# A change to a kernel

A Trainium2 kernel in raw Bass. Each change is traced through the code before it is run; then its result is given, and at the end why.

## The inputs

From the reference program:

~~~python
kernel_name = 'mk_adaln_d1_jaxref_r8_70c74a'
_drawn_inputs = setup_inputs
def setup_inputs(seed: int=0):
    np.random.seed(seed)
    _w = jnp.asarray
    def _L0_attn_setup():
        import math
        import jax, jax.numpy as jnp
        import numpy as np
        HEADS = 16
        key = jax.random.key(seed)
        k1, k2, k3, k4, k5 = jax.random.split(key, 5)
        B, S, D = (2, 256, 128)
        return {'x': jax.random.normal(k1, (B, S, D), dtype=jnp.float32), 'Wqkv': jax.random.normal(k2, (3 * D, D), dtype=jnp.float32) * (1.0 / math.sqrt(D)), 'bqkv': jax.random.normal(k3, (3 * D,), dtype=jnp.float32) * 0.02, 'Wo': jax.random.normal(k4, (D, D), dtype=jnp.float32) * (1.0 / math.sqrt(D)), 'bo': jax.random.normal(k5, (D,), dtype=jnp.float32) * 0.02}
    _L0_attn_in = _L0_attn_setup()
    def _L0_ffn_setup():
        import jax, jax.numpy as jnp
        import numpy as np
        K_TOP = 2
        key = jax.random.key(seed)
        k1, k2, k3 = jax.random.split(key, 3)
        B, S, H, E = (4, 256, 128, 8)
        hidden_states = jax.random.normal(k1, (B, S, H), dtype=jnp.float32)
        router_w = jax.random.normal(k2, (E, H), dtype=jnp.float32) * 0.02
        expert_weights = jax.random.normal(k3, (E, H, H), dtype=jnp.float32) * 0.02
        return {'hidden_states': hidden_states, 'router_w': router_w, 'expert_weights': expert_weights}
    _L0_ffn_in = _L0_ffn_setup()
    _L0_c = _w((lambda *s: np.random.randn(*s).astype(np.float32) * 0.05)(4, 128))
    _L0_wmod = _w((lambda *s: np.random.randn(*s).astype(np.float32) * 0.05)(128, 6 * 128) * 128 ** (-0.5))
    _d = {'L0_attn_x': _L0_attn_in['x'], 'L0_attn_Wqkv': _L0_attn_in['Wqkv'], 'L0_attn_bqkv': _L0_attn_in['bqkv'], 'L0_attn_Wo': _L0_attn_in['Wo'], 'L0_attn_bo': _L0_attn_in['bo'], 'L0_ffn_router_w': _L0_ffn_in['router_w'], 'L0_ffn_expert_weights': _L0_ffn_in['expert_weights'], 'L0_c': _L0_c, 'L0_wmod': _L0_wmod}
    _x0 = _d['L0_attn_x']
    _d['L0_attn_x'] = jax.random.normal(jax.random.fold_in(jax.random.key(seed), 1), (4, 1024, 128), dtype=_x0.dtype)
    del _x0
    return _d
def setup_inputs(seed=0):
    import zlib
    import numpy as np
    out = dict(_drawn_inputs(seed))
    spreads = {}
    factors = {'L0_attn_bqkv': 26.499, 'L0_attn_bo': 8.0}
    for name, (base, spread) in spreads.items():
        noise = np.random.default_rng([zlib.crc32(name.encode()), seed]).standard_normal(out[name].shape)
        drawn = base * np.exp(spread * noise) if base else spread * noise
        out[name] = jnp.asarray(drawn.astype(out[name].dtype))
    for name, factor in factors.items():
        out[name] = (out[name] * factor).astype(out[name].dtype)
    return out
~~~

## The kernel

This version passes the check below. Parts that the changes do not touch are left out, as marked.

~~~python
from contextlib import ExitStack
import concourse.bass as bass
from concourse import mybir
ALU = mybir.AluOpType
ACT = mybir.ActivationFunctionType
AX = mybir.AxisListType
F32 = mybir.dt.float32
F32R = mybir.dt.float32r
U32 = mybir.dt.uint32
I32 = mybir.dt.int32
P = 128
HEADS = 16
# ... lines 13 to 19 left out
def reached(eng, sem, count):
    if not isinstance(count, int) or count > 0:
        eng.wait_ge(sem, count)
# ... lines 23 to 27 left out
def spread(ap, axis, n):
    ap = ap.unsqueeze(axis)
    shape = list(ap.shape)
    shape[axis] = n
    return ap.broadcast_to(shape)
def adaln_block(nc, x, Wqkv, bqkv, Wo, bo, router_w, expert_w, c, wmod, out):
    B, S, D = x.shape
    hd = D // HEADS
    J = HEADS
    R = S // HEADS
    G = P // R
    T = B * S // P
    TB = S // P
    NE = router_w.shape[0]
    TOK = R * J
    KT = TOK // P
    HALF = TOK // 2
    JH = J // 2
# ... lines 46 to 48 left out
    PIECES = ((0, 2), (2, 4), (4, 6), (6, 8))
# ... lines 50 to 55 left out
    with ExitStack() as ctx:
        def sb(name, shape, dt=F32):
            return ctx.enter_context(nc.sbuf_tensor(name, shape, dt))
        def sem(name):
            return ctx.enter_context(nc.semaphore(name))
        x_all = sb("x_all", [P, T, D])
        out_all = sb("out_all", [P, T, D])
        ident = sb("ident", [P, P])
# ... lines 64 to 118 left out
        attn = sb("attn", [P, 8, R])
# ... lines 120 to 122 left out
        valsT = sb("valsT", [P, P])
# ... lines 124 to 126 left out
        moments2 = sb("moments2", [P, 2])
        var_eps2 = sb("var_eps2", [P, 1])
        rstd2 = sb("rstd2", [P, 1])
# ... lines 130 to 136 left out
        router_p = sb("router_p", [P, NE])
# ... lines 138 to 143 left out
        pair_w = sb("pair_w", [P, 2])
        pair_pw = sb("pair_pw", [P, 2])
        bias_w = sb("bias_w", [P, 1])
        coef0 = sb("coef0", [P, NE])
        coef1 = sb("coef1", [P, NE])
        coef = sb("coef", [P, NE])
        weighted = sb("weighted", [P, 2, NE, D])
# ... lines 151 to 159 stand in the diff
        ps_side = ctx.enter_context(nc.psum_tensor("ps_side", [P, 512], F32))
        x_first, x_early, x_rest, c_loaded, wmod_loaded, w_loaded, bqkv_loaded, small_loaded, experts_loaded = (
# ... lines 162 to 168 stand in the diff
        dve_consts = sem("dve_consts")
        setup_dve, setup_pe, setup_act, bv_ready = sem("setup_dve"), sem("setup_pe"), sem("setup_act"), sem("bv_ready")
        experts_are_gated = sem("experts_are_gated")
        names = """
            stats1_done moments1_done var1_done rstd1_done xhat_done xhatT_done hT_done qk_ps_done v_ps_done
            qkT_done qk_hi_done qk_parts_done values_done
            squares_done norms_done norm_max_done normT_done norm_top_done bounded_done
            attn_saved sums_inv_done valsT_done attn_proj_done x_gated_done x1_done
            stats2_done moments2_done var2_done rstd2_done x1hat_done x1hatT_done h2T_done logits_done
# ... lines 178 to 184 stand in the diff
        probs_ready = [[sem(f"probs_ready_{k}_{g}") for g in range(G)] for k in range(KT)]
        pv_done = [sem(f"pv_done_{k}") for k in range(KT)]
        experts_done = [sem(f"experts_done_{n}") for n in range(4)]
        weighted_done = [sem(f"weighted_done_{n}") for n in range(4)]
        M_PE, M_DVE = G * KT + 1, G * KT + 3 + 2 * G
        m_scores, m_taken = sem("m_scores"), sem("m_taken")
        def tiles(eng, tile):
# ... lines 192 to 199 left out
        def slot(k, g):
            return 2 if g == 0 else k % 2
        def plus(eng, t, n):
            return t + n if isinstance(t, int) else eng.snap(t + n)
        def times(eng, t, n):
            return t * n if isinstance(t, int) else eng.to_reg(t * n)
        def batch_of(eng, t):
# ... lines 207 to 215 stand in the diff
            reached(eng, q_loaded, loaded_before)
            for h in range(2):
                rows = qk_parts[h * R:(h + 1) * R, 0].bitcast(F32).rearrange("p a (g r) -> p a g r", g=G)
                for place, a in enumerate((0, 1, 0)):
                    if 3 * h + place not in copies:
                        continue
                    eng.dma_start(q_scr[h, :, place].rearrange("g p r -> p g r"), rows[:, a]).then_inc(q_written, 16)
        def read_q(eng, n1, parity, stacks=range(4)):
            q_count, scores_before = times(eng, n1, 96), times(eng, plus(eng, n1, -2), 1)
            reached(eng, scores_ready[KT - 1][G - 1], scores_before)
            reached(eng, q_written, q_count)
            for g in range(G):
# ... lines 228 to 234 left out
        def store(eng, y1, y):
# ... lines 236 to 238 left out
            if isinstance(y, int):
                eng.dma_start(dst, src).then_inc(out_stored, 16)
            else:
                eng.dma_start(dst.rearrange("t p d -> p t d"), src).then_inc(out_stored, 16)
        def write_attn(eng, w1, rows):
            loaded_before = times(eng, plus(eng, w1, -1), 32)
            reached(eng, ev["attn_saved"], w1)
            reached(eng, a_loaded, loaded_before)
            for n in rows:
                g, h, q = n // 2, n % 2, 32 * n
                eng.dma_start(a_scr[8 * h:8 * h + 8, :, g, :].rearrange("j m r -> m j r"), attn[q:q + hd + 1]).then_inc(a_written, 16)
        block = ctx.enter_context(nc.Block())
        @block.sync
        def _(sp):
            sp.dma_start(c_in[:], c).then_inc(c_loaded, 16)
            sp.dma_start(wmod_in[:, 0:2 * D], wmod[:, 0:2 * D]).then_inc(wmod_loaded, 16)
            sp.dma_start(x_all[:, 0:1, :], x_tiles[:, 0:1, :]).then_inc(x_first, 16)
            sp.dma_start(wqkv_in[:], Wqkv.rearrange("(k p) i -> p k i", p=P)).then_inc(w_loaded, 16)
            bias_parts = bqkv.rearrange("(h i c d o) -> c h d i o", h=2, c=3, d=hd, o=1)
            for h in range(2):
                sp.dma_start(bqk_cols[h * R:(h + 1) * R, 0:1], bias_parts[0, h], allow_slow_non_contiguous=True).then_inc(bias_cols_loaded, 16)
            sp.dma_start(bqk_cols[:, 1:2], bqkv.rearrange("(j c d o) -> c d j o", c=3, d=hd, o=1)[1],
                         allow_slow_non_contiguous=True).then_inc(bias_cols_loaded, 16)
            sp.dma_start(bqkv_rows[:], bqkv.partition_broadcast(P)).then_inc(bqkv_loaded, 16)
            sp.dma_start(x_all[:, 1:4, :], x_tiles[:, 1:4, :]).then_inc(x_early, 16)
            sp.dma_start(wmod_in[:, 2 * D:6 * D], wmod[:, 2 * D:6 * D]).then_inc(wmod_loaded, 16)
            sp.dma_start(wo_in[:], Wo).then_inc(small_loaded, 16)
            sp.dma_start(router_in[:], router_w).then_inc(small_loaded, 16)
            sp.dma_start(bo_rows[:], bo.partition_broadcast(P)).then_inc(small_loaded, 16)
            def write_k(n1):
# ... lines 269 to 272 left out
                for g in range(G):
                    sp.dma_start(k_scr[g].rearrange("a p r -> p a r"), src[:, :, g * R:(g + 1) * R]).then_inc(k_written, 16)
            def read_k(n1, parity):
# ... lines 276 to 278 left out
                for g in range(G):
                    rows = k_scr[g].rearrange("a (d j) r -> (a d) (j r)", d=hd)
                    for h in range(2):
                        p0 = 64 * g + 32 * h
                        sp.dma_start(key_stack[p0:p0 + 32, parity].bitcast(F32).rearrange("p j r -> p (j r)"),
                                     spread(rows, 1, 2)).then_inc(k_loaded, 16)
            def prologue():
# ... lines 286 to 289 left out
                sp.dma_start(experts_in[:], expert_w.rearrange("e h o -> h e o")).then_inc(experts_loaded, 16)
# ... lines 291 to 293 left out
            def read_attn(w1):
                vals_before = times(sp, plus(sp, w1, -1), 1)
                written = times(sp, w1, 64)
                reached(sp, a_written, written)
                reached(sp, ev["valsT_done"], vals_before)
                rows = a_scr.rearrange("j m g r -> j m (g r)")
                sp.dma_start(sums[:], rows[:, hd:hd + 1].broadcast_to([J, hd, P])).then_inc(a_loaded, 16)
                sp.dma_start(attnT[:], rows[:, 0:hd]).then_inc(a_loaded, 16)
            def tile(t, parity, before, after):
                if before:
                    read_attn(t)
                if after >= 2:
                    n1 = plus(sp, t, 3)
                    write_k(n1)
                    write_q(sp, n1)
                    read_k(n1, parity)
                    read_q(sp, n1, parity)
# ... lines 311 to 318 stand in the diff
        @block.gpsimd
        def _(pool):
            g = nc.gpsimd
            g.memset(ident[:], 0.0).then_inc(ident0, 1)
            pool.wait_ge(ident0, 1)
            g.affine_select(out=ident[:], in_=ident[:], compare_op=ALU.not_equal, fill=1.0, base=0,
                            pattern=[[-1, P]], channel_multiplier=1).then_inc(ident_ready, 1)
            for e in range(NE):
# ... lines 327 to 330 left out
            def rstd(u1, stats, var_eps, out_, done_in, done_var, done_out):
                reached_apart(pool, ev[done_in], u1, x_rest, 16)
                g.tensor_scalar(var_eps[:], stats[:, 1:2], EPS, 1.0, ALU.add, ALU.mult).then_inc(ev[done_var], 1)
                reached(pool, ev[done_var], u1)
                g.tensor_tensor(out_[:], var_eps[:], minus_half[:], ALU.pow).then_inc(ev[done_out], 1)
            def squares_of_tile(u1):
                reached(pool, ev["qkT_done"], u1)
                flat, src = squares[:].rearrange("p c t -> p (c t)"), qkT[:].rearrange("p c t -> p (c t)")
                g.tensor_tensor(flat, src, src, ALU.mult).then_inc(ev["squares_done"], 1)
# ... lines 340 to 344 left out
            def gated_x(y, y1):
# ... lines 346 to 352 left out
                g.tensor_tensor(dst, src, bias, ALU.add).then_inc(ev["x_gated_done"], 1)
            def router_tail(y1):
                reached_apart(pool, ev["pair_w_done"], y1, x_rest, 16)
                g.tensor_scalar(coef0[:], expert_ids[:], top_idf[:, 0:1], pair_w[:, 0:1], ALU.is_equal, ALU.mult)\
                    .then_inc(ev["coef0_done"], 1)
                g.tensor_scalar(coef1[:], expert_ids[:], top_idf[:, 1:2], pair_w[:, 1:2], ALU.is_equal, ALU.mult)\
                    .then_inc(ev["coef1_done"], 1)
            def router_coef(y1):
# ... lines 361 to 364 left out
                g.tensor_tensor(coef[:], coef0[:], coef1[:], ALU.add).then_inc(ev["coef_done"], 1)
            def mix_eight(y1, ring):
                reached(pool, weighted_done[2], y1)
                reached(pool, weighted_done[3], y1)
                g.tensor_tensor(mix4[:], weighted[:, ring, 0:4, :], weighted[:, ring, 4:8, :], ALU.add).then_inc(ev["mix4_done"], 1)
                reached(pool, ev["mix4_done"], y1)
                g.tensor_tensor(mix2[:], mix4[:, 0:2, :], mix4[:, 2:4, :], ALU.add).then_inc(ev["mix2_done"], 1)
            def mix_two(y, y1, ring):
                reached(pool, ev["mix2_done"], y1)
                g.tensor_tensor(mixed[:], mix2[:, 0, :], mix2[:, 1, :], ALU.add).then_inc(ev["mixed_done"], 1)
                reached(pool, ev["mixed_done"], y1)
                reached(pool, ev["base_done"], y1)
                if isinstance(y, int):
                    g.tensor_tensor(out_all[:, y, :], base[:, ring, :], mixed[:], ALU.add).then_inc(ev["out_done"], 1)
                else:
                    g.tensor_tensor(out_all[:, bass.ds(y, 1), :], base[:, ring:ring + 1, :],
                                    mixed[:].rearrange("p (a d) -> p a d", a=1), ALU.add).then_inc(ev["out_done"], 1)
            def tile(t, parity, before, after, past=0):
# ... lines 383 to 395 left out
                if past < 4 <= before:
                    mix_two(plus(pool, t, -4), plus(pool, t, -3), parity)
# ... lines 398 to 401 left out
            rstd(1, moments1, var_eps1, rstd1, "moments1_done", "var1_done", "rstd1_done")
            squares_of_tile(1)
            for n1 in (2, 3):
                rstd(n1, moments1, var_eps1, rstd1, "moments1_done", "var1_done", "rstd1_done")
            squares_of_tile(2)
            tiles(pool, body)
            router_tail(T - 2)
# ... lines 409 to 423 stand in the diff
            nc.scalar.activation(c_exp[:], cT[:], ACT.Exp, scale=-1.0).then_inc(setup_act, 1)
            def router(y1):
                reached(act, ev["logits0_done"], y1)
                nc.scalar.activation(router_exp[:], logits0[:], ACT.Exp).then_inc(ev["router_exp_done"], 1)
            def tile(t, parity, before, after):
                t1 = plus(act, t, 1)
                for k in range(KT):
                    for g in range(G):
                        reached(act, scores_ready[k][g], t1)
                        reached(act, pv_done[(k - RING) % KT], t if k < RING else t1)
                        nc.scalar.activation(probs[:, k % RING, g, :], ps_scores[:, slot(k, g), :], ACT.Exp, scale=SCALE)\
                            .then_inc(probs_ready[k][g], 1)
                        if before and 5 <= k * G + g < 9:
                            write_attn(act, t, (k * G + g - 5,))
                        if after == 0 and k == KT - 1 and g == 0:
                            router(t - 1)
                    if k == 0 and before >= 3:
                        router(plus(act, t, -2))
                    if k == 3 and before == 0:
                        read_q(act, 2, 1)
                if before == 4:
                    store(act, plus(act, t, -3), plus(act, t, -4))
# ... lines 446 to 479 stand in the diff
        @block.tensor
        def _(pe):
            def keep_warm(n, dst=ps_scores[:, 0, 0:P]):
                for _ in range(n):
                    nc.tensor.matmul(dst, ident[:], ident[:], start=True, stop=True)
            def modulation(chunk):
                return nc.tensor.matmul(ps_attn[:, chunk * B:(chunk + 1) * B], wmod_in[:, chunk * D:(chunk + 1) * D],
                                        siluT[:], start=True, stop=True)
            def setup_first():
                pe.wait_ge(ident_ready, 1)
                keep_warm(2)
                pe.wait_ge(c_loaded, 16)
                nc.tensor.transpose(ps_attn[:, 0:B], c_in[:], ident[0:B, 0:B]).then_inc(setup_pe, 1)
                keep_warm(2)
                pe.wait_ge(w_loaded, 16)
                for k in range(3):
                    mm = nc.tensor.transpose(ps_scores[:, 2, k * P:(k + 1) * P], wqkv_in[:, k, :], ident[:])
                mm.then_inc(setup_pe, 1)
# ... lines 498 to 502 left out
            def setup_columns():
# ... lines 504 to 509 left out
                nc.tensor.transpose(ps_attn[:, 2 * P:3 * P], wo_in[:], ident[:]).then_inc(setup_pe, 1)
            def setup_gates(k):
                pe.wait_ge(setup_dve, SETUP_COLUMNS)
                for b in range(B):
                    mm = nc.tensor.matmul(ps_side[:, b * D:(b + 1) * D], gate_cols[:, k * B + b:k * B + b + 1].broadcast_to([P, P]),
                                          ident[:], start=True, stop=True)
                mm.then_inc(setup_pe, 1)
            def a_transpose(z1):
                reached(pe, ev["xhat_done"], z1)
                nc.tensor.transpose(ps_side[:, 0:P], xhat[:], ident[:]).then_inc(ev["xhatT_done"], 1)
            def a_project_qk(n1, ring):
                reached(pe, ev["hT_done"], n1)
                for c in range(2):
                    mm = nc.tensor.matmul(ps_side[:, c * P:(c + 1) * P], wqkT[:, c, :], hT[:, ring, :], start=True, stop=True)
                mm.then_inc(ev["qk_ps_done"], 1)
            def a_project_v(u1, ring, col):
                for n in range(G):
                    for odd in range(2):
                        mm = nc.tensor.matmul(ps_side[odd * R:(odd + 1) * R, col + n * R:col + (n + 1) * R],
                                              hT[:, ring, n * R:(n + 1) * R], wvT[:, odd].rearrange("p k d -> p (k d)"),
                                              start=True, stop=True)
                mm.then_inc(ev["v_ps_done"], 1)
            def a_norms(ps, n1):
                reached(pe, ev["squares_done"], n1)
                for n in range(2):
                    mm = nc.tensor.matmul(ps[:, n * J:(n + 1) * J], squares[:, n, :], head_sum[:, n, :], start=True, stop=True)
                mm.then_inc(ev["norms_done"], 1)
            def a_normT(ps, u1):
                reached(pe, ev["norm_max_done"], u1)
                nc.tensor.matmul(ps, norm_max[:].broadcast_to([P, P]), ident_r[:], start=True, stop=True).then_inc(ev["normT_done"], 1)
            def exact_maxima(t, parity):
# ... lines 541 to 543 left out
                for n in range(G * KT):
# ... lines 545 to 548 left out
                    for hh in range(2):
                        mm = nc.tensor.matmul(ps_scores[:, n % 2, hh * HALF:(hh + 1) * HALF],
# ... lines 551 to 553 left out
                    mm.then_inc(m_scores, 1)
                reached(pe, m_taken, taken0 + (1 + G * KT + 3))
                for g in range(G):
                    for k in range(KT):
                        p0 = 64 * g + 32 * (k // 4)
                        mm = nc.tensor.matmul(ps_scores[p0:p0 + 2, g, (k % 4) * P:(k % 4 + 1) * P],
                                              max_parts[:, g * KT + k, :], ident[:], start=True, stop=True,
                                              tile_position=(0, p0))
                mm.then_inc(m_scores, 1)
                reached(pe, m_taken, taken0 + (1 + M_DVE))
            def scores(t, t1, parity, k, exact):
# ... lines 565 to 568 left out
                for g in range(G):
                    for h in range(2):
                        p0 = 64 * g + 32 * h
                        out_ = ps_scores[:, slot(k, g), h * HALF:(h + 1) * HALF]
                        mm = nc.tensor.matmul(out_, key_stack[p0:p0 + 32, parity, 2 * k:2 * k + 2, :].rearrange("p j r -> p (j r)"),
                                              query_stack[p0:p0 + 32, parity, :, :].rearrange("p i r -> p (i r)"),
                                              start=True, stop=not exact, tile_position=(p0, 0))
                        if exact:
                            mm = nc.tensor.matmul(out_, ones[p0:p0 + 2, :], max_rows[p0:p0 + 2, :],
                                                  start=False, stop=True, tile_position=(p0, 0))
                    if exact or h == 1:
                        mm.then_inc(scores_ready[k][g], 1)
            def weigh(t, t1, parity, k):
                if k == 0:
                    reached(pe, ev["attn_saved"], t)
                    reached(pe, ev["values_done"], t1)
                for g in range(G):
                    reached(pe, probs_ready[k][g], t1)
                    for h in range(2):
                        q = 32 * (2 * g + h)
                        mm = nc.tensor.matmul(ps_attn[q:q + 32, :], values[:, parity, g, k, :],
                                              probs[:, k % RING, g, h * HALF:(h + 1) * HALF],
                                              start=(k == 0), stop=(k == KT - 1), tile_position=(0, q))
                mm.then_inc(pv_done[k], 1)
            def c_project(ps, y1, b):
                reached_apart(pe, ev["valsT_done"], y1, setup_dve, SETUP_ALL)
                rhs = wo_gated[:, b, :] if isinstance(b, int) else wo_gated[:, bass.ds(b, 1), :].rearrange("p a d -> p (a d)")
                nc.tensor.matmul(ps[:, 0:P], valsT[:], rhs, start=True, stop=True).then_inc(ev["attn_proj_done"], 1)
            def c_transpose(ps, y1):
                reached(pe, ev["x1hat_done"], y1)
                nc.tensor.transpose(ps[:, 0:P], x1hat[:], ident[:]).then_inc(ev["x1hatT_done"], 1)
            def c_logits(ps, y1, ring):
                reached(pe, ev["h2T_done"], y1)
                nc.tensor.matmul(ps[:, P:P + NE], h2T[:, ring, :], routerT[:], start=True, stop=True)\
                    .then_inc(ev["logits_done"], 1)
            def c_experts(ps, y, b, ring, piece):
                e0, e1 = PIECES[piece]
                if piece == 0:
                    pe.wait_ge(experts_are_gated, min(y + 1, B) if isinstance(y, int) else B)
                if isinstance(b, int):
                    rhs = experts_gated[:, b, e0:e1, :].rearrange("p e d -> p (e d)")
                else:
                    rhs = experts_gated[:, bass.ds(b, 1), e0:e1, :].rearrange("p a e d -> p (a e d)")
                nc.tensor.matmul(ps[:, 4 * P - (e1 - e0) * D:4 * P], h2T[:, ring, :], rhs, start=True, stop=True)\
                    .then_inc(experts_done[piece], 1)
# ... lines 614 to 687 left out
            def tile(t, parity, before, after):
# ... lines 689 to 701 left out
                for k in range(0, KT, 2):
# ... lines 703 to 710 left out
                    if k == 4:
# ... lines 712 to 714 left out
                        side2(ps_side, at, batch, parity, before, after, 0)
                    if k == 6:
                        drained2(at, before, after, 0)
                        side3(ps_side, at, batch, parity, before, after, 0)
                    with pe.If(flag == 0):
                        between_sides(at, parity, before, k + 1, True)
                    with pe.Else():
                        between_sides(at, parity, before, k + 1, False)
            def finish():
# ... lines 724 to 763 stand in the diff
            a_project_qk(1, 0)
            a_project_v(1, 0, 2 * P)
            setup_columns()
            reached(pe, ev["qkT_done"], 1)
            reached(pe, ev["values_done"], 1)
            pe.wait_ge(dve_consts, 2)
            a_norms(ps_scores[:, 1, 0:2 * J], 1)
            a_normT(ps_scores[:, 1, HALF:HALF + P], 1)
# ... lines 772 to 775 left out
            a_norms(ps_side[:, P + NE:P + NE + 2 * J], 2)
# ... lines 777 to 779 left out
        def _(dve):
# ... lines 781 to 794 left out
            def a_xhat(z, z1):
# ... lines 796 to 799 left out
                v.tensor_scalar(dst, src, moments1[:, 0:1], rstd1[:], ALU.subtract, ALU.mult).then_inc(ev["xhat_done"], 1)
# ... lines 801 to 807 left out
            def a_qk(n1):
                reached(dve, ev["qk_ps_done"], n1)
                v.tensor_tensor(qkT[:], ps_side[:, 0:2 * P].rearrange("p (c t) -> p c t", c=2), spread(bqk_cols[:], 2, P),
                                ALU.add).then_inc(ev["qkT_done"], 1)
# ... lines 812 to 825 left out
            def a_norm_max(ps, n1):
                reached(dve, ev["norms_done"], n1)
                v.tensor_reduce(norm_max[:], ps, AX.X, ALU.max).then_inc(ev["norm_max_done"], 1)
# ... lines 829 to 834 left out
            def exact_maxima(t, t1, parity):
                reached_apart(dve, ev["bounded_done"], t1, x_first, 16)
                is_bounded = dve.value_load(bounded_int[0:1, parity, :], min_val=0, max_val=1)
                with dve.If(is_bounded == 0):
                    scores0, taken0 = plus(dve, t, 0) * M_PE, plus(dve, t, 0) * M_DVE
                    for n in range(G * KT):
                        reached(dve, m_scores, scores0 + (n + 1))
                        v.tensor_reduce(row_max[:, n:n + 1], ps_scores[:, n % 2, :], AX.X, ALU.max).then_inc(m_taken, 1)
                    reached(dve, m_taken, taken0 + (1 + G * KT))
                    v.tensor_scalar(max_neg[:], row_max[:], -1.0, None, ALU.mult)
                    v.tensor_scalar(max_hi[:], row_max[:], -1.0, None, ALU.mult).then_inc(m_taken, 1)
# ... lines 846 to 849 left out
                    for g in range(G):
                        for h in range(2):
                            rows = slice(64 * g + 32 * h, 64 * g + 32 * h + 2)
                            v.tensor_copy(max_rows[rows, :], ps_scores[rows, g, 0:HALF]).then_inc(m_taken, 1)
                with dve.Else():
                    dve.sem_inc(m_taken, M_DVE)
            def c_save(y1):
# ... lines 857 to 859 left out
                v.tensor_copy(attn[:].rearrange("p j r -> p (j r)"), ps_attn[:]).then_inc(ev["attn_saved"], 1)
            def c_vals(y1):
                loaded = times(dve, y1, 32)
                reached(dve, a_loaded, loaded)
                v.reciprocal(sums_inv[:], sums[:]).then_inc(ev["sums_inv_done"], 1)
                reached(dve, ev["sums_inv_done"], y1)
                v.tensor_tensor(valsT[:], attnT[:], sums_inv[:], ALU.mult).then_inc(ev["valsT_done"], 1)
            def c_x1(ps, y1, ring):
                reached(dve, ev["attn_proj_done"], y1)
                reached(dve, ev["x_gated_done"], y1)
                v.tensor_tensor(x1[:, ring, :], ps[:, 0:P], x_gated[:], ALU.add).then_inc(ev["x1_done"], 1)
                reached(dve, ev["x1_done"], y1)
                v.bn_stats(stats2[:], x1[:, ring, :]).then_inc(ev["stats2_done"], 1)
                reached_apart(dve, ev["stats2_done"], y1, x_rest, 16)
                v.bn_aggr(moments2[:], stats2[:]).then_inc(ev["moments2_done"], 1)
            def c_x1hat(y1, ring):
                reached(dve, ev["rstd2_done"], y1)
                reached(dve, ev["moments2_done"], y1)
                v.tensor_scalar(x1hat[:], x1[:, ring, :], moments2[:, 0:1], rstd2[:], ALU.subtract, ALU.mult)\
                    .then_inc(ev["x1hat_done"], 1)
            def c_h2T(ps, y, y1, ring):
                experts_before = plus(dve, y1, -2)
                reached(dve, ev["x1hatT_done"], y1)
                reached(dve, experts_done[3], experts_before)
                v.tensor_scalar(h2T[:, ring, :], ps[:, 0:P], mod_col(y, 3), mod_col(y, 2), ALU.mult, ALU.add)\
                    .then_inc(ev["h2T_done"], 1)
            def c_logits(ps, y1):
                logits = ps[:, P:P + NE]
                reached_apart(dve, ev["logits_done"], y1, x_rest, 16)
                v.max(top_logits[:], logits).then_inc(ev["top_logits_done"], 1)
                reached(dve, ev["top_logits_done"], y1)
                v.tensor_scalar(logits0[:], logits, top_logits[:, 0:1], None, ALU.subtract).then_inc(ev["logits0_done"], 1)
            def c_router_top(y1):
# ... lines 893 to 908 left out
                v.tensor_scalar(pair_eps[:], pair_sum[:], TOP_EPS, None, ALU.add).then_inc(ev["pair_eps_done"], 1)
            def c_router_weights(y1):
                reached(dve, ev["pair_eps_done"], y1)
                v.reciprocal(pair_inv[:], pair_eps[:]).then_inc(ev["pair_inv_done"], 1)
                reached(dve, ev["pair_inv_done"], y1)
                reached(dve, ev["top_idf_done"], y1)
                v.tensor_scalar(pair_w[:], top_p[:, 0:2], pair_inv[:], None, ALU.mult).then_inc(ev["pair_w_done"], 1)
            def c_router_base(y, y1, ring):
                reached(dve, ev["pair_w_done"], y1)
                v.tensor_tensor(pair_pw[:], top_p[:, 0:2], pair_w[:], ALU.mult).then_inc(ev["pair_pw_done"], 1)
                reached(dve, ev["pair_pw_done"], y1)
                v.tensor_tensor(bias_w[:], pair_pw[:, 0:1], pair_pw[:, 1:2], ALU.add).then_inc(ev["bias_w_done"], 1)
# ... lines 921 to 925 left out
                v.scalar_tensor_tensor(out=base[:, ring, :], in0=gate, scalar=bias_w[:], in1=x1[:, ring, :], op0=ALU.mult,
                                       op1=ALU.add).then_inc(ev["base_done"], 1)
            def c_weigh(ps, y1, ring, piece):
                e0, e1 = PIECES[piece]
                mix_before = plus(dve, y1, -2)
                reached(dve, experts_done[piece], y1)
                if piece == 0:
                    reached(dve, ev["coef_done"], y1)
                    reached(dve, ev["mix4_done"], mix_before)
                v.tensor_tensor(weighted[:, ring, e0:e1, :],
                                ps[:, 4 * P - (e1 - e0) * D:4 * P].rearrange("p (e d) -> p e d", d=D),
                                spread(coef[:, e0:e1], 2, D), ALU.mult).then_inc(weighted_done[piece], 1)
# ... lines 938 to 969 left out
            def tile(banks, t, parity, before, after, past):
# ... lines 971 to 1015 left out
                if after >= 0 and before:
                    c_vals(t)
                written3(at, before, after, past)
                if after >= 2:
                    a_norm_max(banks[3][:, P + NE:P + NE + 2 * J], at[3])
                if after >= 3:
                    a_hT(at[3], at[4], 1 - parity)
                if past < 2 <= before:
                    c_logits(banks[3], at[-1])
                if past < 3 <= before:
                    c_weigh(banks[3], at[-2], 1 - parity, 1)
                if after == 0:
# ... lines 1028 to 1079 stand in the diff
                return v.tensor_scalar(dst, src, float(k % 2), None, ALU.add)
            def prologue():
                a_hT(0, 1, 0)
                dve.wait_ge(bias_cols_loaded, 16 * 3)
                reached(dve, ev["v_ps_done"], 1)
                a_qk(1)
                a_qk_parts(0, 1)
# ... lines 1087 to 1089 left out
                a_norm_max(ps_scores[:, 1, 0:2 * J], 1)
# ... lines 1091 to 1102 left out
            def head_sums():
# ... lines 1104 to 1106 left out
                v.tensor_reduce(head_rows[:, 1], ident[:].rearrange("p (d j) -> p j d", d=hd), AX.X, ALU.add).then_inc(dve_consts, 1)
# ... lines 1108 to 1180 left out
~~~

## The check

Each version is built for the chip and then run in the instruction-level simulator with its race detector on. The run must end, and the outputs must be finite and agree with the reference within bounds. A version can fail by a data race, a semaphore race, a deadlock, NaN or inf, wrong values, a read of memory that it has not written, or a refusal by the build. The simulator fills memory that was never written with NaN and refuses most reads of bytes that still belong to an earlier tile.

## Change 1, to the kernel above

~~~diff
--- before.py
+++ after.py
@@ -151,9 +151,9 @@
         mix4 = sb("mix4", [P, 4, D])
         mix2 = sb("mix2", [P, 2, D])
         mixed = sb("mixed", [P, D])
-        tail_pairs = sb("tail_pairs", [P, 2, 2, D])
-        tail_four = sb("tail_four", [P, 2, D])
-        tail_sum = sb("tail_sum", [P, D])
+        coef_last = sb("coef_last", [P, NE])
+        last_inv = sb("last_inv", [R, 2 * G, JH])
+        last_rows = sb("last_rows", [R, 2 * G, JH, hd])
         base = sb("base", [P, 2, D])
         ps_scores = ctx.enter_context(nc.psum_tensor("ps_scores", [P, SLOTS, TOK], F32))
         ps_attn = ctx.enter_context(nc.psum_tensor("ps_attn", [P, 512], F32))
@@ -162,7 +162,7 @@
             sem("x_first"), sem("x_early"), sem("x_rest"), sem("c_loaded"), sem("wmod_loaded"), sem("w_loaded"), sem("bqkv_loaded"),
             sem("small_loaded"), sem("experts_loaded"))
         bias_cols_loaded = sem("bias_cols_loaded")
-        out_stored, out_last = sem("out_stored"), sem("out_last")
+        out_stored = sem("out_stored")
         k_written, q_written, k_loaded, q_loaded = sem("k_written"), sem("q_written"), sem("k_loaded"), sem("q_loaded")
         a_written, a_loaded = sem("a_written"), sem("a_loaded")
         ident0, ident_ready, pool_consts = sem("ident0"), sem("ident_ready"), sem("pool_consts")
@@ -178,7 +178,7 @@
             top_logits_done logits0_done router_exp_done router_sum_done router_inv_done router_p_done top_p_done top_id_done
             top_idf_done pair_sum_done pair_eps_done pair_inv_done pair_w_done pair_pw_done bias_w_done
             coef0_done coef1_done coef_done
-            tail_mix_done base_done mix4_done mix2_done mixed_done out_done
+            attn_half_saved last_rowsT_done last_inv_done last_rows_done last_valsT_done experts_summed base_done mix4_done mix2_done mixed_done out_done
         """.split()
         ev = {n: sem(n) for n in names}
         scores_ready = [[sem(f"scores_ready_{k}_{g}") for g in range(G)] for k in range(KT)]
@@ -207,9 +207,14 @@
             return t // TB if isinstance(t, int) else eng.snap(t // TB, min_val=0, max_val=B - 1)
         def tail_bank(n):
             return ps_scores[:, n // 2, (n % 2) * HALF:(n % 2 + 1) * HALF]
-        TAIL_BANKS = {(T - 4, 2): 0, (T - 4, 3): 1, (T - 3, 0): 2, (T - 3, 1): 3, (T - 3, 2): 4, (T - 3, 3): 5,
-                      (T - 2, 0): 0, (T - 2, 1): 1, (T - 2, 2): 2, (T - 2, 3): 3,
-                      (T - 1, 0): 4, (T - 1, 1): 5, (T - 1, 2): 0, (T - 1, 3): 1}
+        TAIL_BANKS = {(T - 4, 2): 0, (T - 4, 3): 1, (T - 3, 0): 2, (T - 3, 1): 3, (T - 3, 2): 0, (T - 3, 3): 1,
+                      (T - 2, 0): 2, (T - 2, 1): 3, (T - 2, 2): 0, (T - 2, 3): 1, (T - 1, 1): 2, (T - 1, 2): 3, (T - 1, 3): 0}
+        LAST_ROWS = ps_scores[0:R, 2, :].rearrange("r (i n m) -> r n i m", i=JH, n=2 * G)
+        def tail_piece(y, piece):
+            return ps_side if (y, piece) == (T - 1, 0) else tail_bank(TAIL_BANKS[y, piece])
+        def tail_sum(y):
+            place = (y - (T - 4)) // 2
+            return tail_bank(4 + y % 2)[:, place * D:(place + 1) * D]
         def write_q(eng, n1, copies=range(6)):
             loaded_before = times(eng, plus(eng, n1, -1), 64)
             reached(eng, ev["qk_parts_done"], n1)
@@ -311,8 +316,6 @@
             prologue()
             sp.dma_start(x_all[:, 4:T, :], x_tiles[:, 4:T, :]).then_inc(x_rest, 16)
             tiles(sp, tile)
-            write_attn(sp, T, (2, 3))
-            read_attn(T)
             for y in range(T - 4, T - 1):
                 store(sp, y + 1, y)
             sp.wait_ge(out_stored, 16 * T)
@@ -409,15 +412,9 @@
             rstd(T - 1, moments2, var_eps2, rstd2, "moments2_done", "var2_done", "rstd2_done")
             router_coef(T - 2)
             gated_x(T - 1, T)
-            mix_eight(T - 3, 0)
-            mix_two(T - 4, T - 3, 0)
+            rstd(T, moments2, var_eps2, rstd2, "moments2_done", "var2_done", "rstd2_done")
             router_tail(T - 1)
             router_coef(T - 1)
-            rstd(T, moments2, var_eps2, rstd2, "moments2_done", "var2_done", "rstd2_done")
-            mix_eight(T - 2, 1)
-            mix_two(T - 3, T - 2, 1)
-            mix_eight(T - 1, 0)
-            mix_two(T - 2, T - 1, 0)
         @block.scalar
         def _(act):
             act.wait_ge(setup_dve, SETUP_CT)
@@ -446,34 +443,40 @@
             write_q(act, 1, (0, 1, 2, 3))
             read_q(act, 1, 0, (0, 1, 2))
             def weigh(y, piece):
-                y1, ring, ps, (e0, e1) = y + 1, y % 2, tail_bank(TAIL_BANKS[y, piece]), PIECES[piece]
+                y1, ring, ps, (e0, e1) = y + 1, y % 2, tail_piece(y, piece), PIECES[piece]
+                factors = coef_last if y == T - 1 else coef
                 reached(act, experts_done[piece], y1)
                 reached(act, ev["coef_done"], y1)
-                reached(act, ev["mix4_done"], y1 - 2)
+                if y < T - 2:
+                    reached(act, ev["mix4_done"], y1 - 2)
+                else:
+                    reached(act, ev["experts_summed"], y - (T - 3))
                 for e in range(e0, e1):
                     ins = nc.scalar.activation(weighted[:, ring, e, :], ps[:, 4 * P - (e1 - e) * D:4 * P - (e1 - e - 1) * D], ACT.Copy,
-                                               scale=coef[:, e:e + 1])
+                                               scale=factors[:, e:e + 1])
                 ins.then_inc(weighted_done[piece], 1)
             def save():
                 reached(act, pv_done[KT - 1], T)
                 reached(act, a_written, 64 * (T - 1))
-                nc.scalar.activation(attn[:].rearrange("p j r -> p (j r)"), ps_attn[:], ACT.Copy).then_inc(ev["attn_saved"], 1)
+                nc.scalar.activation(attn[:, 0:4].rearrange("p j r -> p (j r)"), ps_attn[:, 0:4 * R], ACT.Copy)\
+                    .then_inc(ev["attn_half_saved"], 1)
+                nc.scalar.activation(attn[:, 4:8].rearrange("p j r -> p (j r)"), ps_attn[:, 4 * R:8 * R], ACT.Copy)\
+                    .then_inc(ev["attn_saved"], 1)
             def store_last():
-                reached(act, out_last, 1)
+                reached(act, ev["out_done"], T)
                 act.dma_start(out_tiles[T - 1], out_all[:, T - 1, :]).then_inc(out_stored, 16)
             tiles(act, tile)
             save()
-            write_attn(act, T, (0, 1))
             weigh(T - 4, 2)
             weigh(T - 4, 3)
             weigh(T - 3, 0)
             weigh(T - 3, 1)
             weigh(T - 3, 2)
+            weigh(T - 3, 3)
             router(T - 1)
-            weigh(T - 3, 3)
+            router(T)
             for piece in range(4):
                 weigh(T - 2, piece)
-            router(T)
             weigh(T - 1, 2)
             weigh(T - 1, 3)
             store_last()
@@ -724,40 +727,61 @@
                 for k in (KT - 2, KT - 1):
                     weigh(T - 1, T, 1, k)
                 def experts(y, piece):
-                    c_experts(tail_bank(TAIL_BANKS[y, piece]), y, y // TB, y % 2, piece)
+                    c_experts(tail_piece(y, piece), y, y // TB, y % 2, piece)
+                def sum_experts(y):
+                    for piece in range(4):
+                        reached(pe, weighted_done[piece], y + 1)
+                    for e in range(NE):
+                        mm = nc.tensor.matmul(tail_sum(y), ident[:], weighted[:, y % 2, e, :], start=(e == 0), stop=(e == NE - 1))
+                    mm.then_inc(ev["experts_summed"], 1)
                 reached(pe, weighted_done[1], T - 3)
                 c_project(ps_side, T - 1, (T - 2) // TB)
                 experts(T - 4, 2)
                 experts(T - 4, 3)
+                reached(pe, ev["attn_half_saved"], 1)
+                for i in range(JH):
+                    if i == 4:
+                        reached(pe, ev["attn_saved"], T)
+                    mm = nc.tensor.transpose(ps_scores[0:R, 2, i * P:(i + 1) * P], attn[:, i, :], ident[:])
+                mm.then_inc(ev["last_rowsT_done"], 1)
                 experts(T - 3, 0)
                 experts(T - 3, 1)
+                reached(pe, ev["last_rows_done"], 1)
+                for g in range(G):
+                    mm = nc.tensor.transpose(ps_attn[:, 3 * P + g * R:3 * P + (g + 1) * R],
+                                             last_rows[:, 2 * g:2 * g + 2].rearrange("r h i d -> r (h i d)"), ident[0:R, 0:R])
+                mm.then_inc(ev["last_valsT_done"], 1)
                 c_transpose(ps_side[:, P:2 * P], T - 1)
-                experts(T - 3, 2)
-                experts(T - 3, 3)
+                c_project(ps_attn, T, (T - 1) // TB)
                 c_logits(ps_side[:, P:3 * P], T - 1, 0)
                 reached(pe, weighted_done[2], T - 3)
+                experts(T - 3, 2)
+                reached(pe, weighted_done[3], T - 3)
+                experts(T - 3, 3)
+                sum_experts(T - 4)
+                reached(pe, weighted_done[0], T - 2)
                 experts(T - 2, 0)
-                reached(pe, weighted_done[3], T - 3)
+                keep_warm(2, tail_bank(5)[:, 2 * P:3 * P])
+                c_transpose(ps_attn[:, P:2 * P], T)
+                reached(pe, weighted_done[1], T - 2)
                 experts(T - 2, 1)
-                reached(pe, weighted_done[0], T - 2)
-                experts(T - 2, 2)
-                reached(pe, weighted_done[1], T - 2)
-                experts(T - 2, 3)
-                reached(pe, weighted_done[3], T - 2)
-                keep_warm(4, tail_bank(5)[:, 0:P])
-                reached(pe, ev["attn_saved"], T)
-                c_project(ps_attn, T, (T - 1) // TB)
-                keep_warm(5, tail_bank(5)[:, 0:P])
-                c_transpose(ps_attn[:, P:2 * P], T)
                 c_logits(ps_attn[:, P:3 * P], T, 1)
                 reached(pe, weighted_done[2], T - 2)
+                experts(T - 2, 2)
+                reached(pe, weighted_done[3], T - 2)
+                experts(T - 2, 3)
+                sum_experts(T - 3)
                 experts(T - 1, 0)
-                reached(pe, weighted_done[3], T - 2)
+                reached(pe, weighted_done[0], T - 1)
                 experts(T - 1, 1)
-                reached(pe, weighted_done[0], T - 1)
+                reached(pe, weighted_done[1], T - 1)
                 experts(T - 1, 2)
-                reached(pe, weighted_done[1], T - 1)
+                reached(pe, weighted_done[2], T - 1)
                 experts(T - 1, 3)
+                reached(pe, ev["out_done"], T - 3)
+                sum_experts(T - 2)
+                reached(pe, ev["out_done"], T - 2)
+                sum_experts(T - 1)
             setup_first()
             a_transpose(1)
             pe.wait_ge(setup_dve, SETUP_WQKV)
@@ -1028,52 +1052,62 @@
                     c_router_top(t - 1)
                     c_router_weights(t - 1)
                     c_router_base(t - 2, t - 1, parity)
-            def c_coef(y1):
-                reached(dve, weighted_done[3], y1 - 1)
-                reached(dve, ev["pair_w_done"], y1)
+            def last_values():
+                reached(dve, ev["last_rowsT_done"], 1)
+                v.reciprocal(last_inv[:], LAST_ROWS[:, :, :, hd]).then_inc(ev["last_inv_done"], 1)
+                reached(dve, ev["last_inv_done"], 1)
+                v.tensor_tensor(last_rows[:], LAST_ROWS[:, :, :, 0:hd], spread(last_inv[:], 3, hd), ALU.mult)\
+                    .then_inc(ev["last_rows_done"], 1)
+            def last_valsT():
+                reached(dve, ev["last_valsT_done"], 1)
+                v.tensor_copy(valsT[:], ps_attn[:, 3 * P:4 * P]).then_inc(ev["valsT_done"], 1)
+            def last_coef():
+                reached(dve, ev["coef_done"], T - 1)
+                reached(dve, ev["pair_w_done"], T)
                 v.tensor_scalar(coef0[:], expert_ids[:], top_idf[:, 0:1], pair_w[:, 0:1], ALU.is_equal, ALU.mult)\
                     .then_inc(ev["coef0_done"], 1)
                 v.tensor_scalar(coef1[:], expert_ids[:], top_idf[:, 1:2], pair_w[:, 1:2], ALU.is_equal, ALU.mult)\
                     .then_inc(ev["coef1_done"], 1)
-                reached(dve, ev["coef0_done"], y1)
-                reached(dve, ev["coef1_done"], y1)
-                v.tensor_tensor(coef[:], coef0[:], coef1[:], ALU.add).then_inc(ev["coef_done"], 1)
-            def mix_last():
-                reached(dve, weighted_done[0], T)
-                reached(dve, weighted_done[1], T)
-                v.tensor_tensor(tail_pairs[:, 0], weighted[:, 1, 0:2, :], weighted[:, 1, 2:4, :], ALU.add)\
-                    .then_inc(ev["tail_mix_done"], 1)
-                reached(dve, weighted_done[2], T)
-                reached(dve, weighted_done[3], T)
-                v.tensor_tensor(tail_pairs[:, 1], weighted[:, 1, 4:6, :], weighted[:, 1, 6:8, :], ALU.add)\
-                    .then_inc(ev["tail_mix_done"], 1)
-                reached(dve, ev["tail_mix_done"], 2)
-                v.tensor_tensor(tail_four[:], tail_pairs[:, 0], tail_pairs[:, 1], ALU.add).then_inc(ev["tail_mix_done"], 1)
-                reached(dve, ev["tail_mix_done"], 3)
-                v.tensor_tensor(tail_sum[:], tail_four[:, 0, :], tail_four[:, 1, :], ALU.add).then_inc(ev["tail_mix_done"], 1)
-                reached(dve, ev["tail_mix_done"], 4)
-                reached(dve, ev["base_done"], T)
-                v.tensor_tensor(out_all[:, T - 1, :], base[:, 1, :], tail_sum[:], ALU.add).then_inc(out_last, 1)
+                reached(dve, ev["coef0_done"], T)
+                reached(dve, ev["coef1_done"], T)
+                v.tensor_tensor(coef_last[:], coef0[:], coef1[:], ALU.add).then_inc(ev["coef_done"], 1)
+            def last_weigh(piece):
+                e0, e1 = PIECES[piece]
+                reached(dve, weighted_done[piece], T - 1)
+                reached(dve, experts_done[piece], T)
+                reached(dve, ev["coef_done"], T)
+                reached(dve, ev["experts_summed"], 2)
+                v.tensor_tensor(weighted[:, 1, e0:e1, :], tail_piece(T - 1, piece)[:, 2 * P:4 * P].rearrange("p (e d) -> p e d", d=D),
+                                spread(coef_last[:, e0:e1], 2, D), ALU.mult).then_inc(weighted_done[piece], 1)
+            def add_experts(y):
+                reached(dve, ev["out_done"], y)
+                reached(dve, ev["experts_summed"], y - (T - 5))
+                reached(dve, ev["base_done"], y + 1)
+                v.tensor_tensor(out_all[:, y, :], base[:, y % 2, :], tail_sum(y), ALU.add).then_inc(ev["out_done"], 1)
             def last():
                 c_x1(ps_side, T - 1, 0)
+                last_values()
                 c_x1hat(T - 1, 0)
+                last_valsT()
                 c_h2T(ps_side[:, P:2 * P], T - 2, T - 1, 0)
+                c_x1(ps_attn, T, 1)
                 c_logits(ps_side[:, P:3 * P], T - 1)
+                c_x1hat(T, 1)
                 c_router_top(T - 1)
-                c_vals(T)
+                c_h2T(ps_attn[:, P:2 * P], T - 1, T, 1)
                 c_router_weights(T - 1)
-                c_x1(ps_attn, T, 1)
+                c_logits(ps_attn[:, P:3 * P], T)
+                add_experts(T - 4)
                 c_router_base(T - 2, T - 1, 0)
-                c_x1hat(T, 1)
-                c_h2T(ps_attn[:, P:2 * P], T - 1, T, 1)
-                c_logits(ps_attn[:, P:3 * P], T)
                 c_router_top(T)
                 c_router_weights(T)
-                c_coef(T)
+                last_coef()
+                add_experts(T - 3)
                 for piece in range(2):
-                    c_weigh(tail_bank(TAIL_BANKS[T - 1, piece]), T, 1, piece)
+                    last_weigh(piece)
                 c_router_base(T - 1, T, 1)
-                mix_last()
+                add_experts(T - 2)
+                add_experts(T - 1)
             def save_modulation(k, chunk):
                 dst = mod_tab[:].rearrange("p (b i) k -> p b i k", i=TB)[:, :, :, k]
                 src = spread(ps_attn[:, chunk * B:(chunk + 1) * B], 2, TB)
~~~

### Trace

1. The diff, in order.
 - Buffers: `tail_pairs`, `tail_four` and `tail_sum` go; `coef_last` [128,8], `last_inv` [64,4,8] and `last_rows` [64,4,8,8] come.
 - Semaphores: `out_last` and `tail_mix_done` go; `attn_half_saved`, `last_rowsT_done`, `last_inv_done`, `last_rows_done`, `last_valsT_done` and `experts_summed` come.
 - Helpers: new `TAIL_BANKS`, `LAST_ROWS`, `tail_piece`, and `tail_sum(y)` in banks 4 and 5.
 - sync: the last `write_attn` and `read_attn` go.
 - gpsimd: the tail mixes go; `rstd(T)` now precedes `router_tail(T-1)`.
 - scalar: `weigh` takes new waits and factors; `save` is split; `router` calls move; `store_last` waits on `out_done`.
 - tensor: transposes of `attn` and `last_rows`, identity sums, a new order.
 - vector: `last_values`, `last_valsT`, `last_coef`, `last_weigh`, `add_experts`, a new order.

2. Sizes. D=128, R=64, G=2, T=32, hd=8, JH=8. Removed: 896 words per partition. Added: 8+32+256 = 296 words, so SBUF shrinks. Semaphores rise by 4. The printed ones come to roughly 140 against the 256 on the core, of which some are reserved. `ps_scores` is 6 banks, and with `ps_attn` and `ps_side` makes 8.

3. Do the on-chip transposes give the layout that the scratch round trip gave? `attn[:, i, :]` is [128,64] and becomes [64,128] at columns 128i; column 32n+m of block i is row m of group n. `r (i n m) -> r n i m` gives m=32. The old path used `n // 2, n % 2`, so n=2g+h and head 8h+i. `last_rows[:, 2g:2g+2]` flattened as (h i d) gives partition (8h+i)*8+d and columns g*64+r. That equals `attnT`. The sum row m=hd is the same as `rows[:, hd:hd + 1]`. Layout agrees.

4. Are both halves of `attn` ready? i=0..3 follow `attn_half_saved`; at i=4 PE waits `attn_saved` ≥ 32. `save` waits `a_written` ≥ 64*31 = 1984, and `write_attn` for w1=1..31 yields exactly that. Rows m=9..31 are also transposed. They come from matmuls of 32 `values` columns; the lines filling `values` are left out.

5. `ps_attn`. The `last_rows` transposes write columns 384:512 after `last_rows_done`, which follows `attn_saved`=32, so both ScalarE reads are over. `c_project(ps_attn, T)` waits `valsT_done` ≥ 32, after the DVE copy. Old `valsT` contents: DVE's `c_x1(ps_side, T-1)` waited `attn_proj_done` 31, so their reader is done. `c_transpose` of T follows `x1hat_done` 32, and `c_logits` follows `h2T_done` 32. Each bank handover has a wait.

6. Bank rotation, PE order: (28,2)→0, (28,3)→1, transposes→4,5, (29,0)→2, (29,1)→3. (29,2)→0 after `weighted_done[2]`≥29; (29,3)→1 after [3]≥29. (30,0)→2 after [0]≥30; (30,1)→3 after [1]≥30; (30,2)→0 after [2]≥30; (30,3)→1 after [3]≥30. (31,1)→2 after [0]≥31; (31,2)→3 after [1]≥31; (31,3)→0 after [2]≥31. Each matches the previous tenant's reader.

7. (31,0) goes to `ps_side` columns 256:512, where the logits of T-1 sat at 256:264. The DVE reads them in `c_logits(.., T-1)`, ahead of `c_h2T(.., T)`. PE's `c_logits(.., T, 1)` waits `h2T_done` 32 before `experts(T-1, 0)`. ScalarE/VectorE queues are strict FIFO by the Trainium skill's PSUM page, and the increment comes with h2T's completion. Closed by that wait.

8. Sums: y=28 → bank 4 cols 0:128; 29 → bank 5 cols 0:128; 30 → bank 4 cols 128:256; 31 → bank 5 cols 128:256. `LAST_ROWS` was read before `last_rows_done`, which PE has waited on. Could `start=True` for 30 lose tile 28's result? By the Trainium skill's PSUM page the flag clears bits, not data, and PE waits `out_done` ≥ 29 first. Tile 31 waits ≥ 30. The warming matmul at bank 5 cols 256:384 runs with no group open. The eight matmuls of a sum are adjacent.

9. `weighted` rings. Tile 29 (ring 1) needs `mix4_done` ≥ 28, reached in the loop. Tile 30 (ring 0) needs `experts_summed` ≥ 1; tile 31 (ring 1) needs ≥ 2. `last_weigh` also waits `weighted_done[piece]` ≥ 31, which orders the DVE's increment after ScalarE's. Columns 2P:4P match the PE output.

10. Counts. Pool's `out_done` ends at 28 (last loop y=27). `add_experts(28)` waits 28 and makes 29, and so on to 32. `store_last` waits 32. `out_stored`: 28+3+1 = 32 stores. `coef_done`: Pool to 31, then DVE waits 31 and makes 32.

11. Can the orders lock?
 - DVE reaches `last_values` after PE's transposes; PE's `c_transpose(T-1)` follows the valsT transposes, while DVE issues `c_x1hat(T-1)` then `last_valsT`. No cycle.
 - `c_x1(T)` needs `x_gated_done` 32, issued by Pool before `rstd(T)`. Pool's `rstd(T)` needs `moments2_done` 32, before the DVE's `c_x1hat(T)`.
 - `c_h2T(T)` waits `experts_done[3]` ≥ 30, from (29,3), ahead of PE's `c_transpose(T)`.
 - `router(T)` needs logits of T, which need tile 29's weighing and `router(T-1)`, both already earlier on ScalarE.
 - DVE's `add_experts(T-3)` needs sum 29, which needs `weighted_done` ≥ 30, also earlier.
 - The last sum needs pieces 0,1 from DVE and 2,3 from ScalarE, all issued before any wait for the sum.

12. Moved `rstd(T)`: which order went with it? Before, `rstd2_done` 32 came after `router_tail(T-1)` on Pool, so DVE's `c_x1hat(T)` also covered Pool's reads of `top_idf` and `pair_w`. Now Pool may still be reading them when DVE rewrites them in `c_router_top(T)` and `c_router_weights(T)`. `c_router_weights` prints no wait on `coef0_done`. `last_coef` comes after both writes. The protection can only be in lines 893 to 908. The listed events take about 14 of those 16 lines, which leaves room for a two-line wait like `experts_before`, but it is unseen.

13. Other overwrites. `base[:,0]` for tile 30 is written after `add_experts(28)`; `base[:,1]` for 31 after `add_experts(29)`, same queue, with `out_done` at 29 and 30. `logits0` of T is written after `router_exp_done` 31; `router(T)` overwrites `router_exp` only after `logits0_done` 32, behind DVE's reads. `coef0` and `coef1` are rewritten by DVE after `coef_done` 31.

14. Operands. Each DVE tensor_tensor has one PSUM input; Pool touches no PSUM; PE reads SBUF. Accumulating identity products stays in fp32. All are legal.

15. Weighed: values, banks, counts and progress close on printed waits. The riskiest new access is `experts(T-1, 0)` into `ps_side`, closed by `reached(pe, ev["h2T_done"], y1)`. The remaining doubt is a data race on `top_idf`/`pair_w` if the hidden lines carry no wait. Since no printed line shows a fault, the forecast is a pass.

Verdict before the run: it passes the check (chance of passing: 73 in 100).

### Result

The version passed the check. It also gave the right result on a Trainium2 chip.

## Why change 1 passed

A near version failed with a semaphore race:

~~~text
SemaphoreRace: DVE (I-6855) increments semaphore 232:weighted_done_0 from 31 to 32 and is not ordered after PE (I-5100)'s wait for it >= 31, which can be met by Activation (I-1419) (incremented it to 31) and also by this update: on hardware the wait may pass after either.
~~~

From that version to this one:

~~~diff
--- before.py
+++ after.py
@@ -1074,4 +1074,5 @@
             def last_weigh(piece):
                 e0, e1 = PIECES[piece]
+                reached(dve, weighted_done[piece], T - 1)
                 reached(dve, experts_done[piece], T)
                 reached(dve, ev["coef_done"], T)
~~~

The tightest place is the change of engine on `weighted_done[0]`. ScalarE's `weigh(T - 2, 0)` takes it from 30 to 31, and the DVE's `last_weigh(0)` takes it to 32. The line that keeps this right is `reached(dve, weighted_done[piece], T - 1)`.

The near version differs only in lacking that line. Its other waits do not order the DVE after ScalarE's increment:
- `experts_done[0]` ≥ 32 comes from `experts(T - 1, 0)`. That matmul goes to `ps_side`, and PE issues it before its own wait for 31.
- `coef_done` ≥ 32 is the DVE's own increment.
- `experts_summed` ≥ 2 needs only counts of 30.

The DVE could therefore supply 31 itself. The message says so: PE's wait for >= 31 "can be met by Activation (I-1419)" and also by DVE (I-6855). Which PE wait I-5100 is, the message does not say; likely it is the one after `experts(T - 1, 0)`. There PE would start `experts(T - 1, 1)` in bank 2 before ScalarE had read tile 30's piece 0 from it (wrong values: not run).

The rule drawn from the message and the repair: an increment that could meet another engine's wait must come after that wait or, as here, after the increment that is meant to meet it. With the line, the DVE increments only after ScalarE's 31. The passing run and the chip result agree.

The trace in hindsight. The forecast was right. Step 9 decided it: it names the DVE wait for 31 that orders the two engines' increments, though step 15 ranks the `ps_side` reuse as riskier. Step 14 is false in "Each DVE tensor_tensor has one PSUM input": `coef_last` is added from `coef0` and `coef1`, both in SBUF, so that one has none. The recounted figures hold: 896 and 296 words, net 4 semaphores, 1984, 28+3+1 = 32 stores.

Step 12's doubt about `top_idf` and `pair_w` rested on left-out lines, and "about 14 of those 16 lines" is a guess. The detector's pass settles that no race was reported there, not which line orders it. Steps 4 and 13 also lean partly on left-out lines (`values`, `c_router_top`).

To carry over. When the last increments of a counting semaphore move to another engine, check that the new engine increments only after the old engine's final increment (here by waiting for its count), or only after every other engine's wait for that count, since a third engine's wait for that count could otherwise be met by either.
